# Reordered MLP, interaction-transpose and PSUM-evacuation schedule for the last batch tiles, with a split final z transpose

A Trainium2 kernel in raw Bass, reviewed for correctness before it was run.

## The reference

~~~python
import numpy as np
import jax
import jax.numpy as jnp
def _softmax(x, axis=-1):
    return jax.nn.softmax(x, axis=axis)
def _gelu(x):
    return jax.nn.gelu(x, approximate=True)
def _silu(x):
    return jax.nn.silu(x)
def _sigmoid(x):
    return jax.nn.sigmoid(x)
def _layernorm(x, axis=-1, eps=1e-05):
    m = jnp.mean(x, axis=axis, keepdims=True)
    v = jnp.var(x, axis=axis, keepdims=True)
    return (x - m) / jnp.sqrt(v + eps)
def _scatter_add(tgt, idx, src, axis=0):
    return tgt.at[idx].add(src)
def _segment_sum(src, seg, n):
    return jax.ops.segment_sum(src, seg, n)
kernel_name = 'mk_dlrm_tower_d1_rec_r8_9a555a'
def setup_inputs(seed: int=0):
    np.random.seed(seed)
    _w = jnp.asarray
    def _rec_inputs():
        import jax
        import jax.numpy as jnp
        _tk = jax.random.key(seed)
        ids = jnp.stack([jax.random.randint(jax.random.fold_in(_tk, 200 + f), (512,), 0, v, jnp.int32) for f, v in enumerate([125000, 1000, 12500, 12500, 1250, 1000, 1250, 12500, 1000, 1000, 1000, 1250, 1000, 1000, 1000, 12500, 1000, 12500, 1250, 1000, 1250, 12500, 12500, 1250, 1250, 1000])], axis=1)
        tbl_0 = 0.05 * jax.random.normal(jax.random.fold_in(_tk, 500 + 0), (125000, 128), jnp.float32)
        tbl_1 = 0.05 * jax.random.normal(jax.random.fold_in(_tk, 500 + 1), (1000, 128), jnp.float32)
        tbl_2 = 0.05 * jax.random.normal(jax.random.fold_in(_tk, 500 + 2), (12500, 128), jnp.float32)
        tbl_3 = 0.05 * jax.random.normal(jax.random.fold_in(_tk, 500 + 3), (12500, 128), jnp.float32)
        tbl_4 = 0.05 * jax.random.normal(jax.random.fold_in(_tk, 500 + 4), (1250, 128), jnp.float32)
        tbl_5 = 0.05 * jax.random.normal(jax.random.fold_in(_tk, 500 + 5), (1000, 128), jnp.float32)
        tbl_6 = 0.05 * jax.random.normal(jax.random.fold_in(_tk, 500 + 6), (1250, 128), jnp.float32)
        tbl_7 = 0.05 * jax.random.normal(jax.random.fold_in(_tk, 500 + 7), (12500, 128), jnp.float32)
        tbl_8 = 0.05 * jax.random.normal(jax.random.fold_in(_tk, 500 + 8), (1000, 128), jnp.float32)
        tbl_9 = 0.05 * jax.random.normal(jax.random.fold_in(_tk, 500 + 9), (1000, 128), jnp.float32)
        tbl_10 = 0.05 * jax.random.normal(jax.random.fold_in(_tk, 500 + 10), (1000, 128), jnp.float32)
        tbl_11 = 0.05 * jax.random.normal(jax.random.fold_in(_tk, 500 + 11), (1250, 128), jnp.float32)
        tbl_12 = 0.05 * jax.random.normal(jax.random.fold_in(_tk, 500 + 12), (1000, 128), jnp.float32)
        tbl_13 = 0.05 * jax.random.normal(jax.random.fold_in(_tk, 500 + 13), (1000, 128), jnp.float32)
        tbl_14 = 0.05 * jax.random.normal(jax.random.fold_in(_tk, 500 + 14), (1000, 128), jnp.float32)
        tbl_15 = 0.05 * jax.random.normal(jax.random.fold_in(_tk, 500 + 15), (12500, 128), jnp.float32)
        tbl_16 = 0.05 * jax.random.normal(jax.random.fold_in(_tk, 500 + 16), (1000, 128), jnp.float32)
        tbl_17 = 0.05 * jax.random.normal(jax.random.fold_in(_tk, 500 + 17), (12500, 128), jnp.float32)
        tbl_18 = 0.05 * jax.random.normal(jax.random.fold_in(_tk, 500 + 18), (1250, 128), jnp.float32)
        tbl_19 = 0.05 * jax.random.normal(jax.random.fold_in(_tk, 500 + 19), (1000, 128), jnp.float32)
        tbl_20 = 0.05 * jax.random.normal(jax.random.fold_in(_tk, 500 + 20), (1250, 128), jnp.float32)
        tbl_21 = 0.05 * jax.random.normal(jax.random.fold_in(_tk, 500 + 21), (12500, 128), jnp.float32)
        tbl_22 = 0.05 * jax.random.normal(jax.random.fold_in(_tk, 500 + 22), (12500, 128), jnp.float32)
        tbl_23 = 0.05 * jax.random.normal(jax.random.fold_in(_tk, 500 + 23), (1250, 128), jnp.float32)
        tbl_24 = 0.05 * jax.random.normal(jax.random.fold_in(_tk, 500 + 24), (1250, 128), jnp.float32)
        tbl_25 = 0.05 * jax.random.normal(jax.random.fold_in(_tk, 500 + 25), (1000, 128), jnp.float32)
        _rk = jax.random.fold_in(_tk, 7)
        r_dense_x = -0.000514642 + 1.00011 * jax.random.normal(jax.random.fold_in(_rk, 101), (512, 128), jnp.float32)
        W_top1 = 0.0456912 * jax.random.normal(jax.random.fold_in(_tk, 801), (479, 512), jnp.float32)
        W_top2 = 0.0441942 * jax.random.normal(jax.random.fold_in(_tk, 802), (512, 256), jnp.float32)
        W_top3 = 0.0625 * jax.random.normal(jax.random.fold_in(_tk, 803), (256, 1), jnp.float32)
        b_top1 = jnp.zeros((512,), jnp.float32)
        b_top2 = jnp.zeros((256,), jnp.float32)
        return (r_dense_x, ids, tbl_0, tbl_1, tbl_2, tbl_3, tbl_4, tbl_5, tbl_6, tbl_7, tbl_8, tbl_9, tbl_10, tbl_11, tbl_12, tbl_13, tbl_14, tbl_15, tbl_16, tbl_17, tbl_18, tbl_19, tbl_20, tbl_21, tbl_22, tbl_23, tbl_24, tbl_25, W_top1, b_top1, W_top2, b_top2, W_top3)
    r_dense_x, ids, tbl_0, tbl_1, tbl_2, tbl_3, tbl_4, tbl_5, tbl_6, tbl_7, tbl_8, tbl_9, tbl_10, tbl_11, tbl_12, tbl_13, tbl_14, tbl_15, tbl_16, tbl_17, tbl_18, tbl_19, tbl_20, tbl_21, tbl_22, tbl_23, tbl_24, tbl_25, W_top1, b_top1, W_top2, b_top2, W_top3 = _rec_inputs()
    def _L0_rec_setup():
        import jax, jax.numpy as jnp
        import numpy as np
        F = 26
        D = 128
        B = 2048
        _TRIU_I, _TRIU_J = np.triu_indices(F + 1, k=1)
        _TRIU_I = jnp.asarray(_TRIU_I)
        _TRIU_J = jnp.asarray(_TRIU_J)
        key = jax.random.key(seed)
        k1, k2 = jax.random.split(key)
        sparse_x = jax.random.normal(k1, (B, F, D), dtype=jnp.float32)
        dense_x = jax.random.normal(k2, (B, D), dtype=jnp.float32)
        return {'sparse_x': sparse_x, 'dense_x': dense_x}
    _L0_rec_all = _L0_rec_setup()
    _L0_rec_in = {k: v for k, v in _L0_rec_all.items() if k in ()}
    del _L0_rec_all
    return {'r_dense_x': r_dense_x, 'ids': ids, 'tbl_0': tbl_0, 'tbl_1': tbl_1, 'tbl_2': tbl_2, 'tbl_3': tbl_3, 'tbl_4': tbl_4, 'tbl_5': tbl_5, 'tbl_6': tbl_6, 'tbl_7': tbl_7, 'tbl_8': tbl_8, 'tbl_9': tbl_9, 'tbl_10': tbl_10, 'tbl_11': tbl_11, 'tbl_12': tbl_12, 'tbl_13': tbl_13, 'tbl_14': tbl_14, 'tbl_15': tbl_15, 'tbl_16': tbl_16, 'tbl_17': tbl_17, 'tbl_18': tbl_18, 'tbl_19': tbl_19, 'tbl_20': tbl_20, 'tbl_21': tbl_21, 'tbl_22': tbl_22, 'tbl_23': tbl_23, 'tbl_24': tbl_24, 'tbl_25': tbl_25, 'W_top1': W_top1, 'b_top1': b_top1, 'W_top2': W_top2, 'b_top2': b_top2, 'W_top3': W_top3}
def reference(r_dense_x, ids, tbl_0, tbl_1, tbl_2, tbl_3, tbl_4, tbl_5, tbl_6, tbl_7, tbl_8, tbl_9, tbl_10, tbl_11, tbl_12, tbl_13, tbl_14, tbl_15, tbl_16, tbl_17, tbl_18, tbl_19, tbl_20, tbl_21, tbl_22, tbl_23, tbl_24, tbl_25, W_top1, b_top1, W_top2, b_top2, W_top3):
    import jax
    import jax.numpy as jnp
    def _L0_rec_ref(sparse_x, dense_x):
        import jax, jax.numpy as jnp
        import numpy as np
        F = 26
        D = 128
        B = 2048
        _TRIU_I, _TRIU_J = np.triu_indices(F + 1, k=1)
        _TRIU_I = jnp.asarray(_TRIU_I)
        _TRIU_J = jnp.asarray(_TRIU_J)
        combined = jnp.concatenate([sparse_x, dense_x[:, None, :]], axis=1)
        interact = jnp.einsum('bfd,bgd->bfg', combined, combined)
        return interact[:, _TRIU_I, _TRIU_J]
    e = jnp.stack([tbl_0[ids[:, 0]], tbl_1[ids[:, 1]], tbl_2[ids[:, 2]], tbl_3[ids[:, 3]], tbl_4[ids[:, 4]], tbl_5[ids[:, 5]], tbl_6[ids[:, 6]], tbl_7[ids[:, 7]], tbl_8[ids[:, 8]], tbl_9[ids[:, 9]], tbl_10[ids[:, 10]], tbl_11[ids[:, 11]], tbl_12[ids[:, 12]], tbl_13[ids[:, 13]], tbl_14[ids[:, 14]], tbl_15[ids[:, 15]], tbl_16[ids[:, 16]], tbl_17[ids[:, 17]], tbl_18[ids[:, 18]], tbl_19[ids[:, 19]], tbl_20[ids[:, 20]], tbl_21[ids[:, 21]], tbl_22[ids[:, 22]], tbl_23[ids[:, 23]], tbl_24[ids[:, 24]], tbl_25[ids[:, 25]]], axis=1)
    z = _L0_rec_ref(e, r_dense_x)
    z = z.reshape(z.shape[0], -1)
    h = jnp.concatenate([z, r_dense_x], axis=1)
    h = jnp.maximum(h @ W_top1 + b_top1, 0.0)
    h = jnp.maximum(h @ W_top2 + b_top2, 0.0)
    y = h @ W_top3
    return y
_drawn_inputs = setup_inputs
def setup_inputs(seed=0):
    import zlib
    import numpy as np
    out = dict(_drawn_inputs(seed))
    spreads = {'b_top1': (0.0, 0.1), 'b_top2': (0.0, 0.1)}
    factors = {}
    for name, (base, spread) in spreads.items():
        noise = np.random.default_rng([zlib.crc32(name.encode()), seed]).standard_normal(out[name].shape)
        drawn = base * np.exp(spread * noise) if base else spread * noise
        out[name] = jnp.asarray(drawn.astype(out[name].dtype))
    for name, factor in factors.items():
        out[name] = (out[name] * factor).astype(out[name].dtype)
    return out
~~~

## The kernel before

This version passed the check below.

~~~python
from contextlib import ExitStack
import concourse.bass as bass
from concourse import mybir
P = 128
B = 512
D = 128
NTAB = 26
F = NTAB + 1
DENSE = NTAB
PAIRS = F * (F - 1) // 2
N1, N2 = 512, 256
TILES = B // P
S = 32
SLOTS = P // S
GW = SLOTS * F
GM = (SLOTS - 1) * S + F
QB = 4
GB = S // QB
BANK = 512
ZC = 3
ZK = PAIRS // ZC
C1, C2 = N1 // P, N2 // P
LOOKUP = [1, 5, 8, 9, 10, 12, 13]
NL = len(LOOKUP)
VOC = 1000
VC = 8
VK = VOC // VC
VM = VK // 16 * 16
VA = 2
VD = (VC - VA) // 2
RAW = 3
WARM = 10
ROWB = 3
GATHER = [f for f in range(NTAB) if f not in LOOKUP]
NGA = len(GATHER)
NG = -(-(NGA + 1) // 4)
_parts = [(NGA + 1) * _g // NG for _g in range(NG + 1)]
GROUPS = [([DENSE] + GATHER)[_parts[_g]:_parts[_g + 1]] for _g in range(NG)]
AFTER_TABLE = [[] if _k == 0 else [_k - 1] for _k in range(NL)]
BEFORE = sum(AFTER_TABLE, [])[-1] + 1
LATER = list(range(BEFORE, 2 * NG))
LATER_BANKS = [GB * (_k + 1) // (len(LATER) + 1) for _k in range(len(LATER))]
assert NG <= BEFORE
AHEAD = 2
APACK = 9
def runs(group):
    out = []
    for k, f in enumerate(group):
        if out and out[-1][1] + out[-1][2] == f:
            out[-1][2] += 1
        else:
            out.append([k, f, 1])
    return out
def build(nc, dense, ids, tables, W1, b1, W2, b2, W3, y):
    fp32 = mybir.dt.float32
    fp32r = mybir.dt.float32r
    u32 = mybir.dt.uint32
    i32 = mybir.dt.int32
    ALU = mybir.AluOpType
    ACT = mybir.ActivationFunctionType
    with ExitStack() as ctx:
        def sb(name, shape, dt=fp32):
            return ctx.enter_context(nc.sbuf_tensor(name, shape, dt))
        def ps(name, shape):
            return ctx.enter_context(nc.psum_tensor(name, shape, fp32))
        def sem(name):
            return ctx.enter_context(nc.semaphore(name))
        ids_sb = sb("ids_sb", [P, TILES, NTAB], i32)
        ids_r = sb("ids_r", [P, TILES, NTAB], fp32r)
        rows = sb("rows", [P, ROWB, NGA, D])
        dense_sb = sb("dense_sb", [P, TILES, D])
        ident = sb("ident", [P, P])
        ident_r = sb("ident_r", [P, P], fp32r)
        vnr_i = sb("vnr_i", [P, VC], i32)
        vnr = sb("vnr", [P, VC])
        table_raw = sb("table_raw", [VK, RAW, VC, D])
        table_hi = sb("table_hi", [VK, 2, VC, D], fp32r)
        table_lo = sb("table_lo", [VK, 2, VC, D], fp32r)
        onehot = sb("onehot", [VK, 2, VC, B], fp32r)
        featT = sb("featT", [P, TILES, S, SLOTS, S])
        denseT = sb("denseT", [P, TILES, P])
        gram = sb("gram", [P, 2, F, S])
        gramT = sb("gramT", [P, F, S])
        away = sb("away", [VK, 2, VA, B])
        z = sb("z", [P, 2, PAIRS])
        zT = sb("zT", [ZK, ZC, 2, P])
        w1z = sb("w1z", [ZK, ZC, N1])
        w1d = sb("w1d", [D, N1])
        w2 = sb("w2", [P, C1, N2])
        w3 = sb("w3", [P, C2])
        b1c = sb("b1c", [P, C1])
        b2c = sb("b2c", [P, C2])
        h1T = sb("h1T", [P, 2, C1, P])
        h2T = sb("h2T", [P, 2, C2, P])
        y_row = sb("y_row", [1, P, TILES])
        ps_tp = [ps(f"ps_tp{i}", [P, 4, P]) for i in range(2)]
        ps_gram = [ps(f"ps_gram{i}", [P, BANK]) for i in range(2)]
        ps_z = ps("ps_z", [P, BANK // P, P])
        ps_h1 = [ps(f"ps_h1{i}", [P, TILES, P]) for i in range(2)]
        ps_h2 = ps("ps_h2", [P, BANK // P, P])
        ids_in = sem("ids_in")
        dense_in = sem("dense_in")
        w1_in = sem("w1_in")
        w2_in = sem("w2_in")
        small_in = sem("small_in")
        raw_in = [sem(f"raw_in_{i}") for i in range(RAW)]
        ident_zero = sem("ident_zero")
        ident_ready = sem("ident_ready")
        vnr_ready = sem("vnr_ready")
        rows_in = [[sem(f"rows_in_{t}_{g}") for g in range(NG)] for t in range(TILES)]
        pad_ready = sem("pad_ready")
        rim_ready = sem("rim_ready")
        consts_ready = sem("consts_ready")
        hi_done = sem("hi_done")
        lo_done = sem("lo_done")
        ids_bc = sem("ids_bc")
        onehot_dve = sem("onehot_dve")
        away_done = sem("away_done")
        warm_done = sem("warm_done")
        onehot_act = sem("onehot_act")
        table_done = sem("table_done")
        table_used = sem("table_used")
        group_done = sem("group_done")
        group_used = sem("group_used")
        gram_done = sem("gram_done")
        gram_act = sem("gram_act")
        gram_dve = sem("gram_dve")
        gramT_done = sem("gramT_done")
        z_done = sem("z_done")
        z_act = sem("z_act")
        ztp_done = sem("ztp_done")
        zT_done = sem("zT_done")
        h1_done = sem("h1_done")
        h1_relu = sem("h1_relu")
        h2_done = sem("h2_done")
        h2_relu = sem("h2_relu")
        y_done = sem("y_done")
        y_copied = sem("y_copied")
        y_out = sem("y_out")
        block = ctx.enter_context(nc.Block())
        @block.sync
        def _(sp):
            def load_table(k):
                src = tables[LOOKUP[k]].rearrange("(k c) d -> k c d", c=VC)
                if k >= RAW:
                    sp.wait_ge(hi_done, k - RAW + 1)
                    sp.wait_ge(lo_done, k - RAW + 1)
                sp.dma_start(table_raw[0:VM, k % RAW], src[0:VM]).then_inc(raw_in[k % RAW], 16)
                sp.dma_start(table_raw[VM:VK, k % RAW], src[VM:VK]).then_inc(raw_in[k % RAW], 16)
            sp.dma_start(ids_sb[:, :, :], ids.rearrange("(p t) f -> p t f", t=TILES)).then_inc(ids_in, 16)
            for k in range(RAW):
                load_table(k)
            sp.dma_start(dense_sb[:, :, :], dense.rearrange("(p t) d -> p t d", t=TILES)).then_inc(dense_in, 16)
            for k in range(RAW, NL):
                load_table(k)
            sp.dma_start(w1z[:, :, :], W1[0:PAIRS, :].rearrange("(c k) n -> k c n", c=ZC)).then_inc(w1_in, 16)
            sp.dma_start(w1d[:, :], W1[PAIRS:PAIRS + D, :]).then_inc(w1_in, 16)
            sp.dma_start(w2[:, :, :], W2.rearrange("(c p) n -> p c n", p=P)).then_inc(w2_in, 16)
            with nc.allow_non_contiguous_dma(reason="three short vectors laid along the partitions"):
                sp.dma_start(b1c[:, :], b1.rearrange("(c p) -> p c", p=P)).then_inc(small_in, 16)
                sp.dma_start(b2c[:, :], b2.rearrange("(c p) -> p c", p=P)).then_inc(small_in, 16)
                sp.dma_start(w3[:, :], W3.rearrange("(c p) o -> p (c o)", p=P)).then_inc(small_in, 16)
            sp.wait_ge(y_copied, TILES)
            sp.dma_start(y.rearrange("(a b) o -> a (b o)", a=1), y_row[:, :, :].rearrange("a p t -> a (p t)")
                         ).then_inc(y_out, 16)
            sp.wait_ge(y_out, 16)
        @block.gpsimd
        def _(pool):
            nc.gpsimd.memset(ident[:, :], 0.0).then_inc(ident_zero, 1)
            nc.gpsimd.iota(vnr_i[:, :], pattern=[[1, VC]], base=0, channel_multiplier=VC).then_inc(vnr_ready, 1)
            pool.wait_ge(ident_zero, 1)
            nc.gpsimd.affine_select(out=ident[:, :], in_=ident[:, :], compare_op=ALU.not_equal, fill=1.0,
                                    base=0, pattern=[[-1, P]], channel_multiplier=1).then_inc(ident_ready, 1)
            pool.wait_ge(ident_ready, 1)
            nc.gpsimd.memset(gram[P - S:P, :, :, :], 0.0).then_inc(rim_ready, 1)
            pool.wait_ge(ids_in, 16)
            group_of = {f: g for g, group in enumerate(GROUPS) for f in group}
            for t in range(TILES):
                if t >= ROWB:
                    pool.wait_ge(group_done, NG * (t - ROWB + 1))
                for n, f in enumerate(GATHER):
                    pool.indirect_dma_start(
                        out=rows[:, t % ROWB, n, :], out_offset=None, in_=tables[f],
                        in_offset=bass.IndirectOffsetOnAxis(ap=ids_sb[:, t, f:f + 1].bitcast(u32), axis=0),
                    ).then_inc(rows_in[t][group_of[f]], 16)
        @block.tensor
        def _(pe):
            def broadcast_ids(k):
                f = LOOKUP[k]
                for t in range(TILES):
                    last = nc.tensor.matmul(ps_h1[k % 2][:, t, :], ids_r[:, t, f:f + 1].broadcast_to([P, P]),
                                            ident_r[:, :], start=True, stop=True)
                last.then_inc(ids_bc, 1)
            def lookup(k):
                if k >= 2:
                    pe.wait_ge(table_used, k - 1)
                pe.wait_ge(hi_done, k + 1)
                pe.wait_ge(lo_done, k + 1)
                for c in range(VC):
                    if c in (0, VD):
                        pe.wait_ge(onehot_dve, 2 * k + c // VD + 1)
                    if c == VD and k + 2 < NL:
                        pe.wait_ge(away_done, VA * (k + 1))
                        broadcast_ids(k + 2)
                    if c >= 2 * VD:
                        pe.wait_ge(onehot_act, VA * k + c - 2 * VD + 1)
                    for part in (table_hi, table_lo):
                        last = nc.tensor.matmul(ps_gram[k % 2][:, :], part[:, k % 2, c, :], onehot[:, k % 2, c, :],
                                                start=c == 0 and part is table_hi,
                                                stop=c == VC - 1 and part is table_lo)
                last.then_inc(table_done, 1)
            def transpose_group(n):
                t, g = n // NG, n % NG
                if n >= 2:
                    pe.wait_ge(group_used, n - 1)
                pe.wait_ge(rows_in[t][g], 16 * len([f for f in GROUPS[g] if f != DENSE]))
                for k, f in enumerate(GROUPS[g]):
                    if f == DENSE and t == 0:
                        pe.wait_ge(dense_in, 16)
                    src = dense_sb[:, t, :] if f == DENSE else rows[:, t % ROWB, GATHER.index(f), :]
                    last = nc.tensor.transpose(ps_tp[n % 2][:, k, :], src, ident[:, :])
                last.then_inc(group_done, 1)
            def gram_banks(t, banks):
                if banks[0] == 0:
                    pe.wait_ge(group_used, NG * (t + 1))
                    pe.wait_ge(table_used, NL)
                    if t == 0:
                        pe.wait_ge(pad_ready, 2)
                for g in banks:
                    n = t * GB + g
                    if n >= 2:
                        pe.wait_ge(gram_act, n - 1)
                        pe.wait_ge(gram_dve, n - 1)
                    for k in range(QB):
                        q = g * QB + k
                        last = nc.tensor.matmul(ps_gram[n % 2][0:GM, k * GW:(k + 1) * GW],
                                                featT[:, t, q, :, :].rearrange("d s f -> d (s f)")[:, 0:GM],
                                                featT[:, t, q, :, 0:F], start=True, stop=True)
                    last.then_inc(gram_done, 1)
            def transpose_z(t):
                if t == TILES - 1:
                    pe.wait_ge(z_act, APACK)
                pe.wait_ge(z_done, (F - 1) * (t + 1) - (APACK if t == TILES - 1 else 0))
                if t >= 1:
                    pe.wait_ge(zT_done, t)
                for c in range(ZC):
                    last = nc.tensor.transpose(ps_z[0:ZK, c, :], z[:, t % 2, c * ZK:(c + 1) * ZK], ident[:, :])
                last.then_inc(ztp_done, 1)
            def layer1_dense(t, half):
                if t == 0:
                    pe.wait_ge(w1_in, 32)
                else:
                    pe.wait_ge(h1_relu, C1 * (t - 1) + C1 // 2 * (half + 1))
                for n in range(C1 // 2):
                    m = slice((half * C1 // 2 + n) * P, (half * C1 // 2 + n + 1) * P)
                    nc.tensor.matmul(ps_h1[half][:, n, :], w1d[:, m], denseT[:, t, :], start=n == 0, stop=False)
            def layer1_pairs(t, half):
                pe.wait_ge(zT_done, t + 1)
                for n in range(C1 // 2):
                    m = slice((half * C1 // 2 + n) * P, (half * C1 // 2 + n + 1) * P)
                    for c in range(ZC):
                        last = nc.tensor.matmul(ps_h1[half][:, n, :], w1z[:, c, m], zT[:, c, t % 2, :],
                                                start=False, stop=n == C1 // 2 - 1 and c == ZC - 1)
                last.then_inc(h1_done, 1)
            def layer2(t):
                if t == 0:
                    pe.wait_ge(w2_in, 16)
                else:
                    pe.wait_ge(y_copied, t)
                for c in range(C1):
                    pe.wait_ge(h1_relu, C1 * t + c + 1)
                    for n in range(C2):
                        last = nc.tensor.matmul(ps_h2[:, n, :], w2[:, c, n * P:(n + 1) * P], h1T[:, t % 2, c, :],
                                                start=c == 0 and n == 0, stop=c == C1 - 1 and n == C2 - 1)
                last.then_inc(h2_done, 1)
            def layer3(t):
                pe.wait_ge(h2_relu, C2 * (t + 1))
                if t == 0:
                    pe.wait_ge(small_in, 48)
                for c in range(C2):
                    last = nc.tensor.matmul(ps_h2[0:1, C2, :], w3[:, c:c + 1], h2T[:, t % 2, c, :],
                                            start=c == 0, stop=c == C2 - 1)
                last.then_inc(y_done, 1)
            pe.wait_ge(consts_ready, 3)
            broadcast_ids(0)
            broadcast_ids(1)
            for _ in range(WARM):
                nc.tensor.matmul(ps_z[:, :, :], ident_r[:, :],
                                 ident_r[:, :].rearrange("k (o p) -> k o p", o=1).broadcast_to([P, BANK // P, P]),
                                 start=True, stop=True)
            pe.wait_ge(ident_ready, 1)
            for k in range(NL):
                lookup(k)
                for n in AFTER_TABLE[k]:
                    transpose_group(n)
            at = 0
            for bank, n in zip(LATER_BANKS, LATER):
                gram_banks(0, range(at, bank))
                transpose_group(n)
                at = bank
            gram_banks(0, range(at, GB))
            gram_banks(1, range(0, 4))
            transpose_group(2 * NG)
            gram_banks(1, range(4, GB))
            transpose_z(0)
            transpose_group(2 * NG + 1)
            for t in range(2, TILES):
                for half in range(2):
                    layer1_dense(t - 2, half)
                    layer1_pairs(t - 2, half)
                    transpose_group(NG * t + AHEAD + half)
                layer2(t - 2)
                transpose_z(t - 1)
                if t == TILES - 1:
                    layer1_dense(t - 1, 0)
                    layer1_pairs(t - 1, 0)
                transpose_group(NG * t + NG - 1)
                layer3(t - 2)
                gram_banks(t, range(0, 4))
                if t < TILES - 1:
                    transpose_group(NG * (t + 1))
                gram_banks(t, range(4, GB))
                if t < TILES - 1:
                    transpose_group(NG * (t + 1) + 1)
            t = TILES - 1
            layer1_dense(t - 1, 1)
            layer1_pairs(t - 1, 1)
            layer2(t - 1)
            transpose_z(t)
            for half in range(2):
                layer1_dense(t, half)
            for half in range(2):
                layer1_pairs(t, half)
            layer3(t - 1)
            layer2(t)
            layer3(t)
        @block.scalar
        def _(act):
            def split_hi(k):
                act.wait_ge(raw_in[k % RAW], 32 * (k // RAW + 1))
                if k >= 2:
                    act.wait_ge(table_done, k - 1)
                nc.scalar.copy(table_hi[:, k % 2], table_raw[:, k % RAW]).then_inc(hi_done, 1)
            def write_away(k):
                act.wait_ge(ids_bc, k + 1)
                if k >= 2:
                    act.wait_ge(onehot_act, VA * (k - 1))
                for a in range(VA):
                    nc.scalar.activation(away[:, k % 2, a, :], ps_h1[k % 2][0:VK, :, :].rearrange("k t p -> k (t p)"),
                                         ACT.Abs, scale=-1.0, bias=vnr[0:VK, VC - VA + a:VC - VA + a + 1]
                                         ).then_inc(away_done, 1)
            def write_onehot(k):
                if k >= 2:
                    act.wait_ge(table_done, k - 1)
                for a in range(VA):
                    act.wait_ge(away_done, VA * k + a + 1)
                    nc.scalar.activation(onehot[:, k % 2, VC - VA + a, :], away[:, k % 2, a, :], ACT.Relu, scale=-1.0,
                                         bias=1.0).then_inc(onehot_act, 1)
            def copy_table(k):
                f = LOOKUP[k]
                act.wait_ge(table_done, k + 1)
                nc.scalar.copy(featT[:, :, :, :, f].rearrange("d t q s -> d t s q"),
                               ps_gram[k % 2][:, :].rearrange("d (t s q) -> d t s q", t=TILES, q=S)
                               ).then_inc(table_used, 1)
            def copy_group(n):
                t, g = n // NG, n % NG
                act.wait_ge(group_done, n + 1)
                if DENSE in GROUPS[g]:
                    nc.scalar.copy(denseT[:, t, :], ps_tp[n % 2][:, GROUPS[g].index(DENSE), :])
                for k, f, m in runs(GROUPS[g]):
                    last = nc.scalar.copy(featT[:, t, :, :, f:f + m].rearrange("d q s f -> d f s q"),
                                          ps_tp[n % 2][:, k:k + m, :].rearrange("d f (s q) -> d f s q", q=S))
                last.then_inc(group_used, 1)
            def copy_gram(t, banks):
                if t >= 2:
                    act.wait_ge(gramT_done, t - 1)
                for g in banks:
                    n = t * GB + g
                    act.wait_ge(gram_done, n + 1)
                    for s in (0, 1):
                        src = ps_gram[n % 2][s * S:(s + 1) * S, 0:QB * GW].rearrange(
                            "i (q s j) -> i s j q", q=QB, s=SLOTS)[:, s]
                        last = nc.scalar.copy(gram[s * S:(s + 1) * S, t % 2, :, g * QB:(g + 1) * QB], src)
                    last.then_inc(gram_act, 1)
            def pack_pairs(t, features):
                act.wait_ge(gramT_done, t + 1)
                act.wait_ge(ztp_done, t - 1)
                for j in features:
                    at = j * (2 * F - j - 1) // 2
                    nc.scalar.copy(z[:, t % 2, at:at + F - 1 - j], gramT[:, j, j + 1:F]).then_inc(z_act, 1)
            def relu1(t, half):
                if t == 0:
                    act.wait_ge(small_in, 48)
                act.wait_ge(h1_done, 2 * t + half + 1)
                for n in range(half * C1 // 2, (half + 1) * C1 // 2):
                    nc.scalar.activation(h1T[:, t % 2, n, :], ps_h1[n // 2][:, n % 2, :], ACT.Relu,
                                         bias=b1c[:, n:n + 1]).then_inc(h1_relu, 1)
            def relu2(t):
                act.wait_ge(h2_done, t + 1)
                for n in range(C2):
                    nc.scalar.activation(h2T[:, t % 2, n, :], ps_h2[:, n, :], ACT.Relu,
                                         bias=b2c[:, n:n + 1]).then_inc(h2_relu, 1)
            act.wait_ge(consts_ready, 1)
            nc.scalar.activation(away[:, 0, 0, 0:VC], vnr[0:VK, :], ACT.Abs).then_inc(warm_done, 1)
            act.wait_ge(warm_done, 1)
            act.wait_ge(pad_ready, 1)
            nc.scalar.copy(featT[:, TILES // 2:TILES, :, 0:SLOTS - 1, F:S],
                           featT[:, 0:TILES // 2, :, 0:SLOTS - 1, F:S]).then_inc(pad_ready, 1)
            act.wait_ge(consts_ready, 3)
            write_away(0)
            split_hi(0)
            write_onehot(0)
            write_away(1)
            split_hi(1)
            for k in range(1, NL):
                write_onehot(k)
                if k + 1 < NL:
                    write_away(k + 1)
                    split_hi(k + 1)
                copy_table(k - 1)
                for n in AFTER_TABLE[k - 1]:
                    copy_group(n)
            copy_table(NL - 1)
            for n in AFTER_TABLE[NL - 1]:
                copy_group(n)
            at = 0
            for bank, n in zip(LATER_BANKS, LATER):
                copy_gram(0, range(at, bank))
                copy_group(n)
                at = bank
            copy_gram(0, range(at, GB))
            copy_gram(1, range(0, 4))
            copy_group(2 * NG)
            copy_gram(1, range(4, GB))
            copy_group(2 * NG + 1)
            for t in range(2, TILES):
                for half in range(2):
                    relu1(t - 2, half)
                    copy_group(NG * t + AHEAD + half)
                relu2(t - 2)
                if t == TILES - 1:
                    relu1(t - 1, 0)
                copy_group(NG * t + NG - 1)
                copy_gram(t, range(0, 4))
                if t < TILES - 1:
                    copy_group(NG * (t + 1))
                copy_gram(t, range(4, GB))
                if t < TILES - 1:
                    copy_group(NG * (t + 1) + 1)
            t = TILES - 1
            relu1(t - 1, 1)
            pack_pairs(t, range(APACK))
            relu2(t - 1)
            relu1(t, 0)
            relu1(t, 1)
            relu2(t)
        @block.vector
        def _(dve):
            def split_lo(k):
                dve.wait_ge(hi_done, k + 1)
                if k >= 2:
                    dve.wait_ge(table_done, k - 1)
                nc.vector.tensor_tensor(table_lo[:, k % 2], table_raw[:, k % RAW], table_hi[:, k % 2].bitcast(fp32),
                                        ALU.subtract).then_inc(lo_done, 1)
            def write_onehot(k, starts):
                dve.wait_ge(away_done, VA * (k + 1))
                if k >= 2:
                    dve.wait_ge(table_done, k - 1)
                for c in starts:
                    nc.vector.tensor_tensor(
                        onehot[:, k % 2, c:c + VD, :],
                        ps_h1[k % 2][0:VK, :, :].rearrange("k t (o p) -> k o (t p)", o=1).broadcast_to([VK, VD, B]),
                        vnr[0:VK, c:c + VD].rearrange("k (c o) -> k c o", o=1).broadcast_to([VK, VD, B]),
                        ALU.is_equal).then_inc(onehot_dve, 1)
            def copy_gram(t, banks):
                for g in banks:
                    n = t * GB + g
                    dve.wait_ge(gram_done, n + 1)
                    if g == 0 and t >= 2:
                        dve.wait_ge(gramT_done, t - 1)
                    if n == 0:
                        dve.wait_ge(rim_ready, 1)
                    for s in (2, 3):
                        rows_of = slice(s * S, min((s + 1) * S, GM))
                        src = ps_gram[n % 2][rows_of, 0:QB * GW].rearrange(
                            "i (q s j) -> i s j q", q=QB, s=SLOTS)[:, s]
                        last = nc.vector.tensor_copy(gram[rows_of, t % 2, :, g * QB:(g + 1) * QB], src)
                    last.then_inc(gram_dve, 1)
            def transpose_gram(t):
                dve.wait_ge(gram_act, (t + 1) * GB)
                dve.wait_ge(gram_dve, (t + 1) * GB)
                if t >= 1:
                    dve.wait_ge(z_done, (F - 1) * t)
                nc.vector.transpose(gramT[:, :, :].rearrange("b j i -> b (j i)"),
                                    gram[:, t % 2, :, :].rearrange("p j q -> p (j q)")).then_inc(gramT_done, 1)
            def pack_pairs(t, features):
                dve.wait_ge(gramT_done, t + 1)
                if t >= 2:
                    dve.wait_ge(ztp_done, t - 1)
                for j in features:
                    at = j * (2 * F - j - 1) // 2
                    nc.vector.tensor_copy(z[:, t % 2, at:at + F - 1 - j], gramT[:, j, j + 1:F]).then_inc(z_done, 1)
            def copy_zT(t):
                dve.wait_ge(ztp_done, t + 1)
                if t >= 2:
                    dve.wait_ge(h1_done, 2 * (t - 1))
                nc.vector.tensor_copy(zT[:, :, t % 2, :], ps_z[0:ZK, 0:ZC, :]).then_inc(zT_done, 1)
            def copy_y(t):
                dve.wait_ge(y_done, t + 1)
                nc.vector.tensor_copy(y_row[:, :, t], ps_h2[0:1, C2, :]).then_inc(y_copied, 1)
            dve.wait_ge(vnr_ready, 1)
            nc.vector.tensor_copy(vnr[:, :], vnr_i[:, :]).then_inc(consts_ready, 1)
            dve.wait_ge(ident_ready, 1)
            nc.vector.tensor_copy(ident_r[:, :], ident[:, :]).then_inc(consts_ready, 1)
            nc.vector.memset(featT[:, 0:TILES // 2, :, 0:SLOTS - 1, F:S], 0.0).then_inc(pad_ready, 1)
            dve.wait_ge(ids_in, 16)
            nc.vector.tensor_copy(ids_r[:, :, :], ids_sb[:, :, :]).then_inc(consts_ready, 1)
            dve.wait_ge(consts_ready, 3)
            write_onehot(0, [0])
            split_lo(0)
            write_onehot(0, [VD])
            for k in range(1, NL):
                write_onehot(k, [0])
                split_lo(k)
                write_onehot(k, [VD])
            copy_gram(0, range(GB))
            transpose_gram(0)
            copy_gram(1, range(0, 2))
            pack_pairs(0, range(0, 8))
            copy_gram(1, range(2, 3))
            pack_pairs(0, range(8, 17))
            copy_gram(1, range(3, 4))
            pack_pairs(0, range(17, F - 1))
            copy_gram(1, range(4, GB))
            copy_zT(0)
            transpose_gram(1)
            pack_pairs(1, range(F - 1))
            for t in range(2, TILES):
                copy_zT(t - 1)
                copy_gram(t, range(0, 2))
                copy_y(t - 2)
                copy_gram(t, range(2, GB))
                transpose_gram(t)
                pack_pairs(t, range(F - 1) if t < TILES - 1 else range(APACK, F - 1))
            copy_zT(TILES - 1)
            copy_y(TILES - 2)
            copy_y(TILES - 1)
_INS = ["r_dense_x", "ids"] + [f"tbl_{i}" for i in range(NTAB)] + ["W_top1", "b_top1", "W_top2", "b_top2", "W_top3"]
def kernel(**inputs):
    import numpy as _np
    import concourse.bacc as _bacc
    from concourse import mybir as _mybir
    from concourse.bass_utils import run_bass_kernel_spmd as _run
    nc = _bacc.Bacc("TRN2", target_bir_lowering=False, num_devices=1)
    arrays, aps = {}, []
    for name in _INS:
        a = _np.ascontiguousarray(inputs[name])
        arrays[f"in_{name}"] = a
        aps.append(nc.dram_tensor(f"in_{name}", a.shape, _mybir.dt.from_np(a.dtype), kind="ExternalInput").ap())
    y = nc.dram_tensor("out_y", (B, 1), _mybir.dt.float32, kind="ExternalOutput").ap()
    dense, ids = aps[0:2]
    W1, b1, W2, b2, W3 = aps[2 + NTAB:]
    build(nc, dense, ids, aps[2:2 + NTAB], W1, b1, W2, b2, W3, y)
    r = _run(nc, [arrays], core_ids=[0])
    return r.results[0]["out_y"]
~~~

## The change

The change shortens the tail of the DLRM kernel. The last tile's first z chunk is packed on ScalarE, transposed into the idle `ps_tp[0]` bank and copied to `zT` on its own semaphores, so the layer 1 matmuls of that tile on this chunk can start before VectorE has copied the other chunks to `zT`. `APACK` is now derived as the fewest features that fill that first chunk of `ZK` columns. The MLP work of tile 2 is pulled ahead of the last tile's gram banks, and the ScalarE and VectorE orders are rearranged to match.

~~~diff
--- before.py
+++ after.py
@@ -41,9 +41,9 @@
 LATER = list(range(BEFORE, 2 * NG))
 LATER_BANKS = [GB * (_k + 1) // (len(LATER) + 1) for _k in range(len(LATER))]
 assert NG <= BEFORE
 AHEAD = 2
-APACK = 9
+APACK = next(_n for _n in range(F) if _n * (2 * F - _n - 1) // 2 >= ZK)
 def runs(group):
     out = []
     for k, f in enumerate(group):
         if out and out[-1][1] + out[-1][2] == f:
@@ -129,8 +129,10 @@
         z_done = sem("z_done")
         z_act = sem("z_act")
         ztp_done = sem("ztp_done")
         zT_done = sem("zT_done")
+        ztp_first = sem("ztp_first")
+        zT_first = sem("zT_first")
         h1_done = sem("h1_done")
         h1_relu = sem("h1_relu")
         h2_done = sem("h2_done")
         h2_relu = sem("h2_relu")
@@ -237,25 +239,47 @@
                                                 featT[:, t, q, :, :].rearrange("d s f -> d (s f)")[:, 0:GM],
                                                 featT[:, t, q, :, 0:F], start=True, stop=True)
                     last.then_inc(gram_done, 1)
             def transpose_z(t):
-                if t == TILES - 1:
-                    pe.wait_ge(z_act, APACK)
-                pe.wait_ge(z_done, (F - 1) * (t + 1) - (APACK if t == TILES - 1 else 0))
+                pe.wait_ge(z_done, (F - 1) * (t + 1))
                 if t >= 1:
                     pe.wait_ge(zT_done, t)
                 for c in range(ZC):
                     last = nc.tensor.transpose(ps_z[0:ZK, c, :], z[:, t % 2, c * ZK:(c + 1) * ZK], ident[:, :])
                 last.then_inc(ztp_done, 1)
+            def transpose_last_z():
+                t = TILES - 1
+                pe.wait_ge(z_act, APACK)
+                nc.tensor.transpose(ps_tp[0][0:ZK, 0, :], z[:, t % 2, 0:ZK], ident[:, :]).then_inc(ztp_first, 1)
+                pe.wait_ge(z_done, (F - 1) * (t + 1) - APACK)
+                pe.wait_ge(zT_done, t)
+                for c in range(1, ZC):
+                    last = nc.tensor.transpose(ps_z[0:ZK, c, :], z[:, t % 2, c * ZK:(c + 1) * ZK], ident[:, :])
+                last.then_inc(ztp_done, 1)
+            def layer1_last_pairs():
+                t = TILES - 1
+                for c in range(ZC):
+                    if c == 0:
+                        pe.wait_ge(zT_first, 1)
+                    if c == 1:
+                        pe.wait_ge(zT_done, t + 1)
+                    for half in range(2):
+                        for n in range(C1 // 2):
+                            m = slice((half * C1 // 2 + n) * P, (half * C1 // 2 + n + 1) * P)
+                            last = nc.tensor.matmul(ps_h1[half][:, n, :], w1z[:, c, m], zT[:, c, t % 2, :],
+                                                    start=False, stop=n == C1 // 2 - 1 and c == ZC - 1)
+                        if c == ZC - 1:
+                            last.then_inc(h1_done, 1)
             def layer1_dense(t, half):
                 if t == 0:
                     pe.wait_ge(w1_in, 32)
                 else:
                     pe.wait_ge(h1_relu, C1 * (t - 1) + C1 // 2 * (half + 1))
                 for n in range(C1 // 2):
                     m = slice((half * C1 // 2 + n) * P, (half * C1 // 2 + n + 1) * P)
                     nc.tensor.matmul(ps_h1[half][:, n, :], w1d[:, m], denseT[:, t, :], start=n == 0, stop=False)
-            def layer1_pairs(t, half):
+            def layer1(t, half):
+                layer1_dense(t, half)
                 pe.wait_ge(zT_done, t + 1)
                 for n in range(C1 // 2):
                     m = slice((half * C1 // 2 + n) * P, (half * C1 // 2 + n + 1) * P)
                     for c in range(ZC):
@@ -305,34 +329,33 @@
             transpose_z(0)
             transpose_group(2 * NG + 1)
             for t in range(2, TILES):
                 for half in range(2):
-                    layer1_dense(t - 2, half)
-                    layer1_pairs(t - 2, half)
-                    transpose_group(NG * t + AHEAD + half)
+                    layer1(t - 2, half)
+                transpose_group(NG * t + AHEAD)
+                transpose_z(t - 1)
                 layer2(t - 2)
-                transpose_z(t - 1)
                 if t == TILES - 1:
-                    layer1_dense(t - 1, 0)
-                    layer1_pairs(t - 1, 0)
+                    layer1(t - 1, 0)
+                transpose_group(NG * t + AHEAD + 1)
+                layer3(t - 2)
+                if t == TILES - 1:
+                    layer1(t - 1, 1)
+                    layer2(t - 1)
                 transpose_group(NG * t + NG - 1)
-                layer3(t - 2)
                 gram_banks(t, range(0, 4))
                 if t < TILES - 1:
                     transpose_group(NG * (t + 1))
+                else:
+                    layer3(t - 1)
                 gram_banks(t, range(4, GB))
                 if t < TILES - 1:
                     transpose_group(NG * (t + 1) + 1)
             t = TILES - 1
-            layer1_dense(t - 1, 1)
-            layer1_pairs(t - 1, 1)
-            layer2(t - 1)
-            transpose_z(t)
             for half in range(2):
                 layer1_dense(t, half)
-            for half in range(2):
-                layer1_pairs(t, half)
-            layer3(t - 1)
+            transpose_last_z()
+            layer1_last_pairs()
             layer2(t)
             layer3(t)
         @block.scalar
         def _(act):
@@ -435,23 +458,28 @@
             copy_group(2 * NG + 1)
             for t in range(2, TILES):
                 for half in range(2):
                     relu1(t - 2, half)
-                    copy_group(NG * t + AHEAD + half)
+                copy_group(NG * t + AHEAD)
                 relu2(t - 2)
                 if t == TILES - 1:
                     relu1(t - 1, 0)
+                copy_group(NG * t + AHEAD + 1)
+                if t == TILES - 1:
+                    relu1(t - 1, 1)
+                    relu2(t - 1)
                 copy_group(NG * t + NG - 1)
                 copy_gram(t, range(0, 4))
                 if t < TILES - 1:
                     copy_group(NG * (t + 1))
                 copy_gram(t, range(4, GB))
                 if t < TILES - 1:
                     copy_group(NG * (t + 1) + 1)
             t = TILES - 1
-            relu1(t - 1, 1)
             pack_pairs(t, range(APACK))
-            relu2(t - 1)
+            act.wait_ge(ztp_first, 1)
+            act.wait_ge(h1_done, 2 * (t - 1))
+            nc.scalar.copy(zT[:, 0, t % 2, :], ps_tp[0][0:ZK, 0, :]).then_inc(zT_first, 1)
             relu1(t, 0)
             relu1(t, 1)
             relu2(t)
         @block.vector
@@ -503,9 +531,10 @@
             def copy_zT(t):
                 dve.wait_ge(ztp_done, t + 1)
                 if t >= 2:
                     dve.wait_ge(h1_done, 2 * (t - 1))
-                nc.vector.tensor_copy(zT[:, :, t % 2, :], ps_z[0:ZK, 0:ZC, :]).then_inc(zT_done, 1)
+                c = 1 if t == TILES - 1 else 0
+                nc.vector.tensor_copy(zT[:, c:ZC, t % 2, :], ps_z[0:ZK, c:ZC, :]).then_inc(zT_done, 1)
             def copy_y(t):
                 dve.wait_ge(y_done, t + 1)
                 nc.vector.tensor_copy(y_row[:, :, t], ps_h2[0:1, C2, :]).then_inc(y_copied, 1)
             dve.wait_ge(vnr_ready, 1)
@@ -538,13 +567,15 @@
             for t in range(2, TILES):
                 copy_zT(t - 1)
                 copy_gram(t, range(0, 2))
                 copy_y(t - 2)
-                copy_gram(t, range(2, GB))
+                copy_gram(t, range(2, 4 + t // 2))
+                if t == TILES - 1:
+                    copy_y(t - 1)
+                copy_gram(t, range(4 + t // 2, GB))
                 transpose_gram(t)
                 pack_pairs(t, range(F - 1) if t < TILES - 1 else range(APACK, F - 1))
             copy_zT(TILES - 1)
-            copy_y(TILES - 2)
             copy_y(TILES - 1)
 _INS = ["r_dense_x", "ids"] + [f"tbl_{i}" for i in range(NTAB)] + ["W_top1", "b_top1", "W_top2", "b_top2", "W_top3"]
 def kernel(**inputs):
     import numpy as _np
~~~

## The check

The check is the build for the chip, then a run in the instruction-level simulator with its race detector on. The run must end, and the outputs must be finite and agree with the reference within bounds. The ways it can end:

A. it passes
B. a data race: two accesses to the same memory (SBUF, PSUM or DRAM) that nothing orders, a PSUM bank conflict among them
C. a semaphore race: a wait that different increments can meet, or an increment or clear that is not ordered with a wait and can change what the wait sees
D. deadlock or hang: instructions wait on each other for ever, whether the build finds the cycle, the simulator stops, or the run times out
E. NaN or inf turns up in an output or on the way
F. wrong values: finite, but they differ from the reference by more than the check allows
G. a read of memory that was never written or still holds another tile's data, or an access out of bounds
H. the build refuses the kernel: no space, an operand or instruction that the hardware rules do not allow, or a check of the builder such as low-precision accumulation
I. the chip stops the program with an error

## The review, before the run

Constants: TILES=4, F=27, ZK=117, NG=5, GB=8, C1=4, C2=2. The risk lies in the three hand-ordered streams, so the order of each was traced.

**`ps_h2`, `y_copied` and the new place of `layer2(t - 1)`.** PE in trip t=3 now runs:
- `layer1(1,0..1)`, group 17, `transpose_z(2)`, `layer2(1)`, `layer1(2,0)`
- group 18, `layer3(1)`, `layer1(2,1)`, **`layer2(2)`**
- group 19, `gram_banks(3, 0..3)`, `layer3(2)`, `gram_banks(3, 4..7)`

`layer2(2)` begins with `pe.wait_ge(y_copied, t)`, that is `y_copied >= 2`. It needs `copy_y(0)` and `copy_y(1)`.

VectorE issues `copy_y(0)` in trip t=2. In trip t=3 its order is `copy_zT(2)`, `copy_gram(t, range(0, 2))`, `copy_y(t - 2)`. So `copy_y(1)` stands behind `copy_gram(3, 0..1)`.

That copy first does `dve.wait_ge(gram_done, n + 1)` with n = 24, so it needs 25. After tile 2, `gram_done` is 24. The 25th increment comes from `gram_banks(3, ...)`, which PE issues only after `layer2(2)`.

The cycle is closed:
- PE holds at `y_copied >= 2` with the value at 1.
- VectorE holds at `gram_done >= 25` with the value at 24.
- ScalarE passes `relu1(2,1)`, then holds in `relu2(2)` at `h2_done >= 3`.
- SP holds at `y_copied >= 4`.

The old order had `layer2(2)` after all gram banks of tile 3, so `copy_y(1)` could run first. The change moved `copy_y(2)` into the loop but left `copy_y(1)` behind the first two gram copies. No other code increments `y_copied`.

**Is the hold reached?** Every earlier wait in trip 3 can be met:
- `transpose_z(2)` needs `z_done >= 78` and `zT_done >= 2`; VectorE's trip 2 gives both.
- `layer2(1)` needs `y_copied >= 1`, met by `copy_y(0)`.
- `layer1(2,0)` needs `h1_relu >= 6` and `zT_done >= 3`. `copy_zT(2)` precedes the blocked gram copy.
- Groups 17 and 18 need `group_used` 16 and 17, from copies 15 and 16.
- `layer3(1)` needs `h2_relu >= 4`, from `relu2(1)`.

**Trip t=2 of the new order.** `transpose_z(1)` ahead of `layer2(0)` needs `z_done >= 52`, which VectorE reaches before the loop. `layer2(0)` does not wait on `y_copied`. This trip is safe.

**Last z split.** APACK: 4·49/2 = 98 < 117 and 5·48/2 = 120, so it is 5 and features 0..4 cover columns 0..116. VectorE packs 21, so `z_done` ends at 78+21 = 99, matching `(F - 1) * (t + 1) - APACK`. Columns 117..119 of chunk 1 are covered by the earlier `z_act` wait. Safe.

**`ps_tp[0]` reuse.** Group 18 was its last user. `gram_banks(3)` waits for `group_used >= 20` before `transpose_last_z`. Safe.

**`zT` slot 1.** ScalarE writes chunk 0 and VectorE chunks 1 and 2, which are disjoint. Both wait `h1_done >= 4`, when tile 1 has finished reading. `layer1_last_pairs` waits on `zT_first` and then on `zT_done >= 4`. Safe.

**PSUM accumulation.** In `layer1_dense`, `start` is set only on the first matmul in each `ps_h1` bank. Interleaving the halves in `layer1_last_pairs` touches two separate banks. Final `h1_done` is 8. Safe.

**`copy_y(2)` in its new place.** It follows banks 2..4 of tile 3. PE runs `layer3(2)` before bank 4, and from VectorE bank 5 needs only `gram_dve >= 28`. This would be consistent if it were reached.

**Races before the hold.** Rewrites of `h1T`, `h2T`, `ps_h1` and `ps_z` up to that point keep their old guards. Shapes and dtypes follow existing patterns, so a build refusal is unlikely.

Least trust: `layer2(t - 1)` inside the t=3 trip, against `copy_gram(t, range(0, 2))` before `copy_y(t - 2)`.

A 2%, B 2%, C 1%, D 92%, E 0.5%, F 0.5%, G 0.5%, H 1%, I 0.5%

Forecast: D.

## The result

The version deadlocked.

~~~text
DeadlockException: Deadlock detected!
simulate(): machine quiescent with 8 timeline(s) still parked — deadlock:
  core 0 I-1271: parked on SemWait { wait: SyncWait { sync_type: semaphore, id: 157, ant_name: Some("h2_done"), wait_mode: sem_ge_imm, wait_value: Some(3), wait_reg: None }, receive_overhead_ns: 8 }
  core 0 I-1272: parked on DeviceAcquire { device: Engine { engine: Activation, component: WAIT_STAGE }, role: OTHER, parts: DeviceParts { mask: 65535, mode: 0 } }
  core 0 I-1274: parked on DeviceAcquire { device: Engine { engine: Activation, component: WAIT_STAGE }, role: OTHER, parts: DeviceParts { mask: 65535, mode: 0 } }
  core 0 I-1276: parked on DeviceAcquire { device: Engine { engine: Activation, component: WAIT_STAGE }, role: OTHER, parts: DeviceParts { mask: 65535, mode: 0 } }
  core 0 I-1566: parked on SemWait { wait: SyncWait { sync_type: semaphore, id: 145, ant_name: Some("gram_done"), wait_mode: sem_ge_imm, wait_value: Some(25), wait_reg: None }, receive_overhead_ns: 11 }
  core 0 I-1640: parked on SemWait { wait: SyncWait { sync_type: semaphore, id: 96, ant_name: Some("barrier_Pool_Activation_PE_DVE_SP_gather"), wait_mode: sem_ge_imm, wait_value: Some(4), wait_reg: None }, receive_overhead_ns: 8 }
  core 0 I-83: parked on SemWait { wait: SyncWait { sync_type: semaphore, id: 160, ant_name: Some("y_copied"), wait_mode: sem_ge_imm, wait_value: Some(4), wait_reg: None }, receive_overhead_ns: 0 }
  core 0 I-899: parked on SemWait { wait: SyncWait { sync_type: semaphore, id: 160, ant_name: Some("y_copied"), wait_mode: sem_ge_imm, wait_value: Some(2), wait_reg: None }, receive_overhead_ns: 12 }
  Core 0: DVE waits for PE, PE waits for DVE.
  Core 0: DVE is stuck at I-1566 (EventSemaphore, just before kernel.py:515): gram_done (Sem145) is 24 and must be >= 25. PE I-924 (Matmult, kernel.py:238) would add 1, but comes 19 instructions after I-899, where PE is stuck; 7 more instructions would add to it.
  Core 0: PE is stuck at I-899 (EventSemaphore, just before kernel.py:297): y_copied (Sem160) is 1 and must be >= 2. DVE I-1573 (TensorCopy, kernel.py:539) would add 1, but comes 5 instructions after I-1566, where DVE is stuck; 2 more instructions would add to it.
  Core 0: PL is stuck at I-1640 (EventSemaphore, just after kernel.py:184): barrier_Pool_Activation_PE_DVE_SP_gather (Sem96) is 0 and must be >= 4. ACT I-1631 (Drain, just after kernel.py:424) would add 1, but comes 36 instructions after I-1271, where ACT is stuck; 3 more instructions would add to it.
[cut]
~~~

## The repair

A later version passed the same check. Against the failing version:

~~~diff
--- before.py
+++ after.py
@@ -566,12 +566,11 @@
             pack_pairs(1, range(F - 1))
             for t in range(2, TILES):
                 copy_zT(t - 1)
-                copy_gram(t, range(0, 2))
                 copy_y(t - 2)
-                copy_gram(t, range(2, 4 + t // 2))
+                copy_gram(t, range(0, 5))
                 if t == TILES - 1:
                     copy_y(t - 1)
-                copy_gram(t, range(4 + t // 2, GB))
+                copy_gram(t, range(5, GB))
                 transpose_gram(t)
                 pack_pairs(t, range(F - 1) if t < TILES - 1 else range(APACK, F - 1))
             copy_zT(TILES - 1)
~~~

## Why

**The order of each stream in trip t=3, the last of `for t in range(2, TILES)`.**

PE runs:
- `layer1(1, 0)`, `layer1(1, 1)`, group 17, `transpose_z(2)`, `layer2(1)`, `layer1(2, 0)`
- group 18, `layer3(1)`, `layer1(2, 1)`, `layer2(2)`
- group 19, then `gram_banks(t, range(0, 4))`, `layer3(2)` and the other four banks

VectorE runs `copy_zT(2)`, `copy_gram(t, range(0, 2))`, `copy_y(1)`, then more gram copies.

So on PE, `layer2(2)` stands before the first gram bank of tile 3. On VectorE, the copy of that bank stands before `copy_y(1)`.

**The waits.** `layer2(t)` opens with `pe.wait_ge(y_copied, t)`, here 2. The first increment of `y_copied` comes from `copy_y(0)` in trip t=2, and the second can only come from `copy_y(1)`.

The copy of bank 0 opens with `dve.wait_ge(gram_done, n + 1)`. With n = 3·8 + 0 = 24 it asks for 25. Tiles 0 to 2 give 24 increments, and the 25th is the first bank that PE issues after `layer2(2)`. Each stream is in order, so neither moves.

**The tool agrees in numbers.** VectorE stands where "gram_done (Sem145) is 24 and must be >= 25". The missing increment is on PE, "19 instructions after I-899". It and "7 more instructions" make the eight banks of tile 3.

PE stands where "y_copied (Sem160) is 1 and must be >= 2". VectorE's I-1573 and "2 more" make the three remaining `copy_y` calls, so I-1573 is `copy_y(1)`. ScalarE at `h2_done` 3, SP at `y_copied` 4 and the Pool engine at the end barrier are consequences.

**What made the cycle.** The change moved `layer2(t - 1)` with t=3, which is `layer2(2)`, from after the loop to ahead of `gram_banks(t, range(0, 4))`. In the passing version `copy_gram(t, range(0, 2))` also preceded `copy_y(t - 2)`, but `layer2(2)` came after every gram bank. The change moved `copy_y(t - 1)` into the loop and left `copy_y(t - 2)` where it was.

**The repair.** One move cures it: `copy_y(t - 2)` now follows `copy_zT(t - 1)` directly and precedes all gram copies.
- In trip t=3 it waits for `y_done >= 2`, which comes from `layer3(1)`; PE issues that before `layer2(2)`.
- What PE needs from VectorE before `layer3(1)` stands ahead of `copy_y(1)` in VectorE's stream: `copy_zT(2)` keeps its place in front.
- In trip t=2 it waits for `layer3(0)`, which PE issues before `gram_banks(2, ...)`.

The new ranges do nothing of their own. `4 + t // 2` is 5 for t=2 and t=3, so the split at bank 5 is unchanged, and merging `range(0, 2)` with `range(2, 5)` only follows from the move.

This is a cure, since no wait was dropped. Dropping the `y_copied` wait would be wrong: `layer2` writes `ps_h2`, the one bank from which `copy_y` may still be reading the previous tile's row, so PE and VectorE could be in that bank at once.

The rest of the change passed the same check in the later version. By reading (not run), putting `layer2(t - 1)` back after the gram banks on PE alone would not do: `gram_banks(3, ...)` waits for `group_used >= 20`, and ScalarE's `copy_group(19)` now stands behind `relu2(2)`, which waits for `layer2(2)`. Not settled: what the repaired order costs in time.

## On a chip

A chip should hang here too, because the cycle lies in the kernel's own semaphore waits and two in-order streams, not in a rule of the checker. The Trainium skill page "Debugging Trainium Hangs" lists an unsatisfiable set of semaphore waits as a cause of hangs, and describes a stuck execute ending in `NRT_TIMEOUT` or status 1204. No chip run is shown.

## The review in hindsight

The forecast was right, and the cause it named is the one the tool printed, with the same values: `y_copied` at 1 against 2 and `gram_done` at 24 against 25. The deciding step was to write out PE's and VectorE's trip t=3 in issue order and then ask, for the `y_copied >= 2` wait, which call gives the second increment and what stands in front of it. It also predicted the ScalarE hold at `h2_done >= 3` and the SP hold at `y_copied >= 4`.

Two small flaws. "Every earlier wait in trip 3 can be met" is followed by a list that leaves some waits out, among them those of `layer1(2, 1)`, which stands just before the hold; it needs `h1_relu >= 8`, met by `relu1(1, 1)`, and `zT_done >= 3`, met by `copy_zT(2)`. And "features 0..4 cover columns 0..116" is loose: they cover 0..119, as its own next lines use. Neither bears on the result.

## What to carry to other kernels

When work is moved earlier in one engine's in-order stream, take every wait it carries, find the call on the other engine that gives the needed increment, and list what stands in front of that call. If one of those items waits for something the first engine issues only after the moved work, the streams deadlock. Check each consumer that frees a buffer, not only the one that was moved along: here `copy_y(2)` was moved and `copy_y(1)` was the one needed. Mend the order rather than drop the wait when the wait guards reuse of a live PSUM bank.
